# A change to a kernel

A Trainium2 kernel in raw Bass. Each change is traced through the code before it is run; then its result is given, and at the end why.

## The inputs

From the reference program:

~~~python
kernel_name = 'mk_xattn_ffn_d1_seqx_r4_0aba3b'
~~~

The reference program's inputs, by name, type and shape:

~~~text
x: float32 [32, 128, 256]
ctx_1024: float32 [32, 128, 256]
L0_xattn_Wq: float32 [256, 256]
L0_xattn_bq: float32 [256]
L0_xattn_Wk: float32 [256, 256]
L0_xattn_bk: float32 [256]
L0_xattn_Wv: float32 [256, 256]
L0_xattn_bv: float32 [256]
L0_xattn_Wd: float32 [256, 256]
L0_xattn_bd: float32 [256]
L0_ffn_w_red: float32 [256, 16]
L0_ffn_wg: float32 [8, 16]
L0_ffn_W1: float32 [8, 256, 512]
L0_ffn_b1: float32 [8, 512]
L0_ffn_W2: float32 [8, 512, 256]
L0_ffn_b2: float32 [8, 256]
~~~

## The kernel

This version passes the check below. Parts that the changes do not touch are left out, as marked.

~~~python
import concourse.bass as bass
from concourse import mybir
from contextlib import ExitStack
P = 128
C = 256
NH = 16
HD = C // NH
NT = 32
NTOK = NT * P
NE = 8
HID = 512
NG = 16
KC = C // P
KH = HID // P
NS = NT + NE - 1
# ... lines 16 to 25 stand in the diff
NB = P // NH
NC_ = NB // 2
NG_ = NH
W3 = 3 * HD
XR = 14
XC = 4
CR = 5
RB = 6
YR = 4
# ... lines 35 to 43 left out
LAST = NT + 9
FIRST = NT + 2
HOLD = NT - CR
ROUTE = R1 + 7
SLOTS_AT = {t: (t - FIRST,) for t in range(FIRST, LAST + 1)}
NEXT = LAST + 1 - FIRST
# ... lines 50 to 65 stand in the diff
    return 0 <= s < NS
def build(nc, x, xc, wkvT, wqT, wdT, Wd, bkvq, bd, bd_col, w_redT, wgT_in, wg, W1b, W2, b2, out):
    f32, bf16, i32 = mybir.dt.float32, mybir.dt.bfloat16, mybir.dt.int32
    ALU, ACT, AX = mybir.AluOpType, mybir.ActivationFunctionType, mybir.AxisListType.X
    qkv_scr = nc.dram_tensor("qkv_scr", [NT // 2, P, NH, 2, W3], f32, kind="Internal").ap()
    row_scr = nc.dram_tensor("row_scr", [NTOK, ROW], f32, kind="Internal").ap()
    es = ExitStack()
    with es:
        def sb(name, shape, dt=f32):
            return es.enter_context(nc.sbuf_tensor(name, shape, dt))
        S = {n: es.enter_context(nc.semaphore(n)) for n in SEMS}
# ... lines 77 to 80 left out
        wA = sb("wA", [P, KC * (3 * C + NL)])
        wT = wA[:, :].rearrange("p (a n) -> p a n", a=KC)
        wD = sb("wD", [P, KC, EXT])
        gate = wT[:, :, 3 * C:3 * C + NL]
        bqkv = sb("bqkv", [P, 3, C])
        bdb = sb("bdb", [P, EXT])
        ones = sb("ones", [P, P], bf16)
        ident = sb("ident", [P, P])
        mask4 = sb("mask4", [P, NC_])
# ... lines 90 to 104 left out
        xt = sb("xt", [P, XR, EXT])
        qsum = sb("qsum", [P, KC])
        qkv = [sb(f"qkv{k}", [P, NH, 2, W3]) for k in range(2)]
        ql = [sb(f"ql{k}", [P, NH, 2, W3]) for k in range(2)]
        pad = sb("pad", [P, 3, 4 * C])
        x0 = sb("x0", [P, 2 * NH * P])[:, :]
        kx = x0[:, 0:2 * NG_ * NC_ * HD].rearrange("p (k n) -> p k n", k=2)
        cp = [sb(f"cp{k}", [P, KC, P]) for k in range(2)]
        ax = sb("ax", [P, NG_ * NC_ * HD])
        a2 = [sb(f"a2{k}", [P, C]) for k in range(2)]
        mx = sb("mx", [P, NH])
        sm = sb("sm", [P, NH])
# ... lines 117 to 129 stand in the diff
            return es.enter_context(nc.psum_tensor(name, [P, 512], f32))
        bT, bQ, bKV, bO, bY, bA, bL, bX = (bank(n) for n in ("bT", "bQ", "bKV", "bO", "bY", "bA", "bL", "bX"))
        lg = bL[:, 0:C].rearrange("p (g j) -> p g j", g=NH)
        pr = bX[:, 0:C]
        def fl(t):
            return t[:, :, :].rearrange("p a b -> p (a b)")
        x1 = fl(pad)
# ... lines 137 to 144 left out
        nr2, nrm, nri = (sb(n, [P, NE]) for n in ("nr2", "nrm", "nri"))
# ... lines 146 to 149 left out
        oh = sb("oh", [P, NT, NE], bf16)
        idg = sb("idg", [P, NSP], i32)
        ids = sb("ids", [P, NSP], i32)
        texp = sb("texp", [P, NSP], i32)
        ohe = oh[:, :, :].rearrange("p n e -> p e n")
        ohe_a = oh[:, 0:R1, :].rearrange("p n e -> p e n")
# ... lines 156 to 172 left out
        selr = [x0[:, 1152 * k:1152 * (k + 1)].bitcast(bf16).rearrange("p (r n) -> p r n", n=SELR)[:, :, 0:NH2]
                for k in range(2)]
        selk = [x0[:, 2304 + 720 * k:3024 + 720 * k].bitcast(bf16)[:, 0:3 * S2P * NH2]
# ... lines 176 to 183 left out
        ig = [sb(f"ig{k}", [P, 1], i32) for k in range(RB)]
        isc = [sb(f"isc{k}", [P, 1], i32) for k in range(YR)]
        gr = [r0[:, k * ROW:(k + 1) * ROW] for k in range(RB)]
        yo = [r0[:, RB * ROW + k * C:RB * ROW + (k + 1) * C] for k in range(YR)]
        w1s = [r1[:, k * W1W:(k + 1) * W1W] for k in range(2)]
        hT = [wA[:, k * HID:(k + 1) * HID].rearrange("p (k c) -> p k c", k=KH) for k in range(2)]
        gT = [wA[:, 2 * HID + k * C:2 * HID + (k + 1) * C].rearrange("p (a c) -> p a c", a=KC) for k in range(2)]
# ... lines 191 to 196 stand in the diff
            return in_.unsqueeze(2).broadcast_to((P, NG_, NC_, HD))
        def quarter(t):
            return t.rearrange("p (g c i) -> p g c i", g=NG_, c=NC_)
        mask_k = mask4[:, :].unsqueeze(1).unsqueeze(3).broadcast_to((P, NG_, NC_, HD))
        def sync_setup(eng):
            eng.dma_start(wT[:, :, 2 * C:3 * C], wqT).then_inc(S["ld_wq"], 16)
            eng.dma_start(wT[:, :, 0:2 * C], wkvT).then_inc(S["ld_wkv"], 16)
            eng.dma_start(bqkv[:, :, :].rearrange("p k c -> p (k c)"), bkvq.broadcast_to((P, 3 * C))
                          ).then_inc(S["ld_b"], 16)
        def sync_setup_output(eng):
            eng.dma_start(wst, Wd.rearrange("(a p) c -> p a c", p=P)).then_inc(S["ld_wo"], 16)
            eng.dma_start(wD[:, :, 0:C], wdT).then_inc(S["ld_wd"], 16)
            eng.dma_start(bdb[:, 0:C], bd.rearrange("(o n) -> o n", o=1).broadcast_to((P, C))).then_inc(S["ld_bd"], 16)
# ... lines 210 to 216 left out
        def sync_x(eng, n):
            if n < NT:
                if n >= XR:
                    eng.wait_ge(S["x2"], n - XR + 2)
                eng.dma_start(xt[:, n % XR:n % XR + 2, 0:C], x[n // 2]).then_inc(S[f"ld_x{n // 2 % 3}"], 16)
        def sync_xc(eng, c):
            if c < NT:
                if c >= XC:
                    eng.wait_ge(S["qq"], c - XC + 2)
                eng.dma_start(xcT[:, c % XC:c % XC + 2, :, :], xc[c // 2]).then_inc(S[f"ld_c{c // 2 % 2}"], 16)
        def sync_inputs(eng):
            eng.wait_ge(S["ld_xx"], 16)
            sync_xc(eng, 2)
            sync_x(eng, 2)
            eng.wait_ge(S["ld_x0"], 16)
            sync_setup_output(eng)
            sync_x(eng, 4)
        def sync_row(eng, g):
            if live(g):
                eng.wait_ge(S["nb"], g + 1)
                eng.wait_ge(S["score"], g + 1)
                eng.dma_start(row_scr[g * P:(g + 1) * P, :], cat[g % CR][:, 0:ROW]).then_inc(S[f"st_r{g % CR}"], 16)
        def sync_attention(eng):
            sync_inputs(eng)
            for t in range(LAST + 2):
                p = t // 2
                if live(t) and t % 2 == 1:
# ... lines 244 to 249 stand in the diff
                    if p > 1:
                        eng.wait_ge(S["kx"], t - 3)
                        eng.wait_ge(S["pad"], t - 3)
                    for h in range(2):
# ... lines 254 to 260 stand in the diff
                m = t - B2_IN
                if 0 <= m < B2_PARTS:
                    if m == 0:
                        eng.wait_ge(S["gxs"], 1)
                    h = NE * C // B2_PARTS
                    eng.dma_start(b2b[:, m * h:(m + 1) * h], b2.rearrange("e c -> (e c)").rearrange("(o n) -> o n", o=1)
                                  [:, m * h:(m + 1) * h].broadcast_to((P, h))).then_inc(S["ld_b2"], 16)
# ... lines 268 to 278 stand in the diff
            eng.affine_select(out=ident[:, :], in_=ident[:, :], compare_op=ALU.not_equal, fill=1.0,
                              base=0, pattern=[[-1, P]], channel_multiplier=1).then_inc(S["ident"], 1)
            eng.iota(io_r1[:, :], [[1, P]], base=0, channel_multiplier=0, allow_small_or_imprecise_dtypes=True)
            eng.iota(io_k1[:, :], [[P, NSP]], base=0, channel_multiplier=0,
                     allow_small_or_imprecise_dtypes=True).then_inc(S["iotas"], 1)
# ... lines 284 to 305 left out
        def pool_context(eng, a):
            if live(a):
# ... lines 308 to 311 left out
                if a > 1:
                    eng.wait_ge(S["kv"], a - 1)
                for k in range(KC):
                    i_ = eng.tensor_copy(cp[a % 2][:, k, :].rearrange("p (e c h g) -> p e c h g", e=2, c=NC_, h=2),
                                         xcT[:, a % XC, KC + k, :].rearrange("p (h c e g) -> p e c h g", e=2, c=NC_, h=2))
                i_.then_inc(S["cp"], 1)
        def pool_attention(eng):
            for t in range(-1, LAST + 1):
                n, v, w, d, z = t + 1, t - 2, t - 8, t - 9, t - 5
                if t == -1:
                    pool_norm(eng)
                    pool_context(eng, 0)
                if live(n) or live(d):
                    if live(n):
# ... lines 326 to 338 stand in the diff
                    pool_constants(eng)
                if live(z):
                    if z == 0:
                        eng.wait_ge(S["mask4"], 1)
                    eng.wait_ge(S[f"ld_q{z // 2 % 2}"], (z // 4 + 1) * 32)
                    if z > 1:
                        eng.wait_ge(S["qk"], z - 1)
                    if z == 1:
                        eng.wait_ge(S["gx"], 1)
                    if 0 <= t - ROUTE - 1 < len(PIECES):
                        done, count = PIECES[t - ROUTE - 1]
                        eng.wait_ge(S[done], count)
                    eng.tensor_tensor(quarter(kx[:, z % 2, :]), spread(ql[z // 2 % 2][:, :, z % 2, 0:HD]), mask_k,
                                      ALU.mult).then_inc(S["kx"], 1)
                if t == FIRST:
                    pool_ffn(eng, 0)
                if live(v):
# ... lines 356 to 358 left out
                    eng.wait_ge(S["qad"], v + 1)
                    eng.tensor_tensor(xt[:, v % XR, :], xt[:, v % XR, :], bdb[:, :], ALU.add).then_inc(S["xb"], 1)
                if live(w):
                    eng.wait_ge(S["gm"], w + 1)
                    eng.tensor_scalar(glog[:, w, :], cat[w % CR][:, C:C + NE], gm[:, :], None,
                                      ALU.add).then_inc(S["gsub"], 1)
# ... lines 365 to 367 left out
        def pool_ffn(eng, s):
# ... lines 369 to 371 left out
            if slotted(c):
# ... lines 373 to 375 left out
                eng.tensor_copy(isc[k][:, :], (idg if c < S1 else ids)[:, c:c + 1]).then_inc(S["isc"], 1)
                eng.wait_ge(S["isc"], c + 1)
                eng.wait_ge(S["yo"], c + 1)
# ... lines 379 to 382 left out
        def pool_gather(eng, a):
            if a == 0:
                eng.wait_ge(S["idg_a"], 1)
                for k in range(CR):
                    eng.wait_ge(S[f"st_r{k}"], len(range(k, R1, CR)) * 16)
            if a == S1:
                eng.wait_ge(S["idg"], 1)
                eng.wait_ge(S["ids"], 1)
                for k in range(CR):
                    eng.wait_ge(S[f"st_r{k}"], len(range(k, NT, CR)) * 16)
            if slotted(a):
                k = a % RB
                if a >= RB:
                    eng.wait_ge(S[f"gat{k}"], a // RB * 16)
                eng.tensor_copy(ig[k][:, :], idg[:, a:a + 1]).then_inc(S["ig"], 1)
                eng.wait_ge(S["ig"], a + 1)
                if a >= RB:
                    eng.wait_ge(S["yo"], a + 1 - RB)
# ... lines 401 to 407 left out
        def vector_setup(eng):
            eng.memset(pad[:, :, :], 0.0).then_inc(S["pad0"], 1)
            eng.wait_ge(S["iotas"], 1)
            for wide, row, n in ((io_r, io_r1, P), (io_k, io_k1, NSP)):
                eng.tensor_copy(wide[:, :, :], row[:, :].unsqueeze(2).broadcast_to((P, n, NT // 2))
                                ).then_inc(S["wide"], 1)
            eng.wait_ge(S["ld_g"], 16)
            eng.tensor_tensor(wgs, wgb, wgb, ALU.mult).then_inc(S["gsq"], 1)
            eng.wait_ge(S["gsq"], 1)
            eng.tensor_reduce(nr2[:, :], wgs.rearrange("p (e g) -> p e g", e=NE), AX,
                              ALU.add).then_inc(S["nr2"], 1)
            eng.wait_ge(S["nr2"], 1)
            eng.tensor_scalar(nrm[:, :], nr2[:, :], 1e-8, None, ALU.max).then_inc(S["nmax"], 1)
            eng.wait_ge(S["wqs"], 1)
            eng.tensor_tensor(wT[:, :, 2 * C:3 * C], wT[:, :, 2 * C:3 * C],
                              bX[:, 0:C].unsqueeze(1).broadcast_to((P, KC, C)), ALU.add).then_inc(S["wTq"], 1)
            eng.wait_ge(S["ld_gr"], 16)
            eng.tensor_reduce(wsum[:, :], wrT, AX, ALU.add, negate=True).then_inc(S["ctr0"], 1)
            eng.wait_ge(S["ctr0"], 1)
            eng.scalar_tensor_tensor(wrc[0:NG, :, :].rearrange("p a c -> p (a c)"), wsum[:, :].broadcast_to((NG, C)),
                                     1.0 / C, wrT, ALU.mult, ALU.add).then_inc(S["ctr"], 1)
            eng.wait_ge(S["gpow"], 1)
            eng.wait_ge(S["gmm"], 1)
            eng.tensor_tensor(gate[:, :, 0:NE], bY[:, C:C + KC * NE].rearrange("p (a e) -> p a e", a=KC),
                              nri[:, :].unsqueeze(1).broadcast_to((P, KC, NE)), ALU.mult).then_inc(S["gate"], 1)
            eng.wait_ge(S["ident"], 1)
            eng.tensor_reduce(mask4[:, :], ident[:, :].rearrange("p (x c) -> p c x", c=NC_), AX,
# ... lines 435 to 468 stand in the diff
                eng.wait_ge(S["ld_b"], 16)
            if a > 3:
                eng.wait_ge(S[f"st_q{a // 2 % 2}"], a // 4 * 16)
            eng.tensor_tensor(record(a)[:, 0:3:2, :, :], bKV[:, :].rearrange("p (w x c) -> p w x c", w=2, c=HD),
                              bqkv[:, 0:2, :].rearrange("p w (x c) -> p w x c", c=HD), ALU.add).then_inc(S["kvad"], 1)
        def vector_q(eng, a):
            eng.wait_ge(S["qq"], a + 1)
            eng.wait_ge(S["rs"], a + 1)
            eng.scalar_tensor_tensor(record(a)[:, 1, :, :], bQ[:, 0:C].rearrange("p (x c) -> p x c", c=HD),
                                     cat[(a - 10) % CR][:, RX:RX + 1],
                                     bqkv[:, 2, :].rearrange("p (x c) -> p x c", c=HD), ALU.mult, ALU.add)
            if a >= XR:
                eng.wait_ge(S["x2"], a - XR + 1)
            eng.tensor_copy(xt[:, a % XR, C:EXT], bQ[:, C:EXT]).then_inc(S["qad"], 1)
# ... lines 483 to 491 stand in the diff
                    eng.tensor_copy(bdb[:, C:EXT], bY[:, 304:304 + NL])
                    eng.tensor_copy(wD[:, :, C:EXT], bY[:, 320:320 + KC * NL].rearrange("p (a e) -> p a e", a=KC)
                                    ).then_inc(S["gxs"], 1)
                if live(s0):
                    eng.wait_ge(S["qk"], s0 + 1)
                    eng.tensor_reduce(mx[:, :], lg, AX, ALU.max).then_inc(S["mx"], 1)
                    eng.wait_ge(S["mx"], s0 + 1)
                    eng.tensor_tensor(lg, lg, mx[:, :].unsqueeze(2).broadcast_to((P, NH, NH)),
                                      ALU.subtract).then_inc(S["lsub"], 1)
                if t == ROUTE + 7:
                    vector_early(eng, 7)
                if live(s1) and t < STEADY:
                    expand(eng, s1)
                if live(s0) and t < STEADY:
                    normed(eng, s0)
                if live(w):
                    eng.wait_ge(S["wd"], w + 1)
                    eng.wait_ge(S["xb"], w + 1)
                    if w >= CR:
                        eng.wait_ge(S[f"st_r{w % CR}"], w // CR * 16)
                    eng.tensor_tensor(cat[w % CR][:, 0:EXT], bY[:, 0:EXT], xt[:, w % XR, :],
                                      ALU.add).then_inc(S["x2"], 1)
                    eng.wait_ge(S["x2"], w + 1)
                    if w > 0:
                        eng.wait_ge(S["gsub"], w)
                    eng.tensor_reduce(gm[:, :], cat[w % CR][:, C:C + NE], AX, ALU.max,
# ... lines 518 to 523 stand in the diff
                    vector_q(eng, a)
                if live(s0) and t >= STEADY:
                    normed(eng, s0)
                if t >= NT + 8:
                    vector_late(eng, t - NT - 8)
                for s in SLOTS_AT.get(t, ()):
                    vector_weights(eng, s)
                    if live(s1 + 1) and t + 1 >= STEADY:
                        expand(eng, s1 + 1)
                    vector_turned(eng, s)
                    vector_down(eng, s)
        def record(a):
            return qkv[a // 2 % 2][:, :, a % 2, :].rearrange("p x (w c) -> p w x c", c=HD)
        def vector_early(eng, part):
            def after(i_):
                rv_a[0] += 1
                i_.then_inc(S["rv_a"], 1)
                eng.wait_ge(S["rv_a"], rv_a[0])
            if part == 0:
                eng.wait_ge(S["const"], 1)
                eng.wait_ge(S["wide"], 2)
                eng.wait_ge(S["gsub"], R1)
                after(eng.scalar_tensor_tensor(key_a, glog[:, 0:R1, :], 0.0, io_e[:, 0:R1, :], ALU.is_ge, ALU.mult))
                after(eng.tensor_reduce(top_a, key_a, AX, ALU.max))
                eng.tensor_tensor(oh[:, 0:R1, :], key_a, top_a.unsqueeze(2).broadcast_to((P, R1, NE)),
                                  ALU.is_equal).then_inc(S["oh_a"], 1)
            if part == 1:
                eng.wait_ge(S["cnt_a"], 1)
                after(eng.tensor_tensor_scan(inc_a.rearrange("p e n -> p (e n)"),
                                             seg_a[:, :, :].rearrange("p e n -> p (e n)"),
                                             bY[:, EXT:EXT + NE * R1], 0.0, ALU.mult, ALU.add))
                eng.tensor_copy(pre_a, bA[:, C:C + NE * R1].rearrange("p (e n) -> p e n", e=NE)
                                ).then_inc(S["cnt_r"], 1)
                after(eng.scalar_tensor_tensor(gtm_a, inc_a[:, :, R1 - 1:R1].broadcast_to((P, NE, R1)), 1.0 - P,
# ... lines 558 to 571 left out
            if part == 4:
# ... lines 573 to 579 left out
                eng.tensor_scalar(texp[:, 0:S1], tsum_a, float(NE - 1), None, ALU.min).then_inc(S["texp_a"], 1)
            if part in (5, 6):
                k = part - 5
                n = slice(k * NH1, (k + 1) * NH1)
                eng.tensor_tensor(selr_a[k], io_r[:, :, 0:NH1], posr_a[:, n].unsqueeze(1)
                                  .broadcast_to((P, P, NH1)), ALU.is_equal).then_inc(S["selr_a"], 1)
                after(eng.tensor_tensor(selk_a[k][:, 0, :, :], io_k[:, 0:S1, 0:NH1],
                                        posk_a[:, n].unsqueeze(1).broadcast_to((P, S1, NH1)), ALU.is_equal))
                eng.tensor_scalar(selk_a[k][:, 1, :, :], selk_a[k][:, 0, :, :], pid[:, :], None,
                                  ALU.mult).then_inc(S["selp_a"], 1)
# ... lines 590 to 600 left out
        def vector_late(eng, part):
# ... lines 602 to 635 left out
            if part in (3, 4):
                k = part - 3
                n = slice(k * NH2, (k + 1) * NH2)
                eng.tensor_tensor(selr[k], io_r[:, :, :], posr[:, n].unsqueeze(1).broadcast_to((P, P, NH2)),
                                  ALU.is_equal).then_inc(S["selr"], 1)
                after(eng.tensor_tensor(selk[k][:, 0, :, :], io_k[:, 0:S2P, :],
                                        posk[:, n].unsqueeze(1).broadcast_to((P, S2P, NH2)), ALU.is_equal))
                eng.tensor_scalar(selk[k][:, 1, :, :], selk[k][:, 0, :, :], pid[:, :], None,
                                  ALU.mult).then_inc(S["selp"], 1)
                eng.tensor_tensor(selk[k][:, 2, :, :], selk[k][:, 0, :, :],
                                  io_n[:, n].unsqueeze(1).broadcast_to((P, S2P, NH2)),
                                  ALU.mult).then_inc(S["selk"], 1)
            if part == 5:
# ... lines 649 to 651 left out
                eng.tensor_scalar(texp[:, S1:NS], tsum, float(NE - 1), None, ALU.min).then_inc(S["texp"], 1)
                eng.wait_ge(S["invmm"], 1)
                after(eng.tensor_copy(inv2, bO[:, S2P:S2P + S2]))
                eng.scalar_tensor_tensor(idg[:, S1:NS], bO[:, 2 * S2P:2 * S2P + S2], float(P), inv2, ALU.mult,
                                         ALU.add).then_inc(S["idg"], 1)
                after(eng.scalar_tensor_tensor(inv, bO[:, 2 * S2P:2 * S2P + S2], float(P), inv2, ALU.mult, ALU.add))
                after(eng.tensor_scalar(emp, bO[:, 0:S2], -float(NTOK), float(NTOK), ALU.mult, ALU.add))
                eng.tensor_tensor(ids[:, S1:NS], emp, inv, ALU.add).then_inc(S["ids"], 1)
# ... lines 660 to 662 left out
        def vector_weights(eng, s):
# ... lines 664 to 667 left out
            if n == S1:
                eng.wait_ge(S["texp"], 1)
            if slotted(n):
                ex = eng.value_load(texp[0:1, n:n + 1], min_val=0, max_val=NE - 1)
                if n > 1:
                    eng.wait_ge(S["gel"], n - 1)
                eng.tensor_scalar(w1s[n % 2], w1f[:, bass.ds(ex * W1W, W1W)], 1.0, None,
                                  ALU.mult).then_inc(S["w1s"], 1)
        def vector_turned(eng, s):
            n = s - 1
            if slotted(n):
                eng.wait_ge(S["gtr"], n + 1)
                if n > 1:
                    eng.wait_ge(S["up"], n - 1)
                eng.tensor_copy(gT[n % 2][:, :, :], bT[:, 0:C].rearrange("p (a c) -> p a c", a=KC)).then_inc(S["gT"], 1)
        def vector_down(eng, s):
            b = s - 3
            if b == 0:
                eng.wait_ge(S["ld_b2"], 16 * B2_PARTS)
# ... lines 687 to 693 stand in the diff
                if b >= YR:
                    eng.wait_ge(S[f"sca{k}"], b // YR * 16)
# ... lines 696 to 715 stand in the diff
            eng.dma_start(xcT[:, 0, :, :], xc[0][:, 0, :, :]).then_inc(S["ld_cc"], 16)
            eng.dma_start(xt[:, 0, 0:C], x[0][:, 0, :]).then_inc(S["ld_xx"], 16)
            eng.dma_start(wrT, w_redT).then_inc(S["ld_gr"], 16)
            with nc.allow_non_contiguous_dma("wg transposed, 128 elements"):
                eng.dma_start(wgT[:, :], wgT_in).then_inc(S["ld_gt"], 16)
            eng.wait_ge(S["filled"], 2)
# ... lines 722 to 742 stand in the diff
                        eng.wait_ge(S["pvo"], z - 2)
                    if z == 0:
                        eng.wait_ge(S["pad0"], 1)
                    for h in range(2):
                        n = slice(64 * h, 64 * (h + 1))
                        i_ = eng.activation(pad[n, z % 3, :].rearrange("p (k g h d) -> p k g h d", k=2, g=NG_, h=2)
# ... lines 749 to 766 stand in the diff
                        eng.wait_ge(S["wd"], s1)
                    eng.activation(oT[:, :, :].rearrange("p m (i b) -> p m i b", i=NH),
                                   bO[:, 0:C].rearrange("p (m b i) -> p m i b", m=KC, i=NH),
                                   ACT.Copy).then_inc(S["oT"], 1)
                for s in SLOTS_AT.get(t, ()):
                    scalar_rows(eng, s)
                    if t != FIRST + 2:
# ... lines 774 to 797 stand in the diff
                k = n % RB
                eng.wait_ge(S[f"gat{k}"], (n // RB + 1) * 16)
                if n > 1:
                    eng.wait_ge(S["gtr"], n - 1)
                eng.activation(xg[n % 2], gr[k][:, 0:C], ACT.Identity, bias=gr[k][:, NB_:NB_ + 1],
                               scale=gr[k][:, RS:RS + 1]).then_inc(S["xg"], 1)
        def scalar_ffn(eng, s):
            a = s - 2
            if slotted(a):
                eng.wait_ge(S["up"], a + 1)
                if a > 1:
                    eng.wait_ge(S["down"], a - 1)
                for k in range(KH):
                    i_ = eng.activation(hT[a % 2][:, k, :], bH[a % 2][:, k * P:(k + 1) * P], ACT.Gelu,
                                        bias=w1s[a % 2][:, KC * HID + k:KC * HID + k + 1])
                i_.then_inc(S["gel"], 1)
        def fill(eng, n, bank_=bX):
            for _ in range(n):
                eng.transpose(bank_[:, 0:P], ident[:, :], ident[:, :])
        def tensor_setup(eng):
# ... lines 818 to 820 left out
            fill(eng, 4, bA)
        def tensor_means(eng):
            eng.wait_ge(S["ld_wq"], 16)
            for k in range(KC):
                i_ = eng.matmul(bX[:, 0:C], mean, wT[:, k, 2 * C:3 * C], start=(k == 0), stop=(k == KC - 1))
            i_.then_inc(S["wqs"], 1)
        def tensor_weights(eng):
            eng.wait_ge(S["ctr"], 1)
            eng.wait_ge(S["ld_gt"], 16)
            for k in range(KC):
                i_ = eng.matmul(bY[:, C + k * NE:C + (k + 1) * NE], wrc[0:NG, k, :], wgT[:, :], start=True, stop=True)
            i_.then_inc(S["gmm"], 1)
        def tensor_kv(eng, a):
            if a > 0:
                eng.wait_ge(S["kvad"], a)
# ... lines 836 to 842 left out
            for k in range(KC):
                i_ = eng.matmul(bKV[:, C:2 * C], cp[a % 2][:, k, :], wT[:, k, C:2 * C], start=(k == 0),
                                stop=(k == KC - 1))
            i_.then_inc(S["kv"], 1)
        def logits(eng, out_, stat, moving):
            for q in range(2):
                for m in range(KC):
                    for r in range(4):
                        g = 8 * q + 4 * m + r
                        i_ = eng.matmul(out_[32 * r:32 * (r + 1), m * P:(m + 1) * P]
# ... lines 853 to 856 left out
        def values(eng, out_, stat, moving):
            for q in range(2):
                for m in range(KC):
                    for r in range(4):
                        g = 8 * q + 4 * m + r
                        i_ = eng.matmul(out_[32 * r:32 * (r + 1), m * P + q * 64:m * P + (q + 1) * 64],
# ... lines 863 to 866 left out
        def tensor_attention(eng):
            for t in range(LAST + 1):
                a, s0, s1, w = t, t - 6, t - 7, t - 8
                if t < 8:
                    tensor_project(eng, a)
                if live(s0):
                    eng.wait_ge(S["kx"], s0 + 1)
                    eng.wait_ge(S["pad"], s0 + 1)
                    if s0 > 0:
                        eng.wait_ge(S["exp"], s0)
                    logits(eng, bL, pad[:, s0 % 3, 0:2 * C], kx[:, s0 % 2, :]).then_inc(S["qk"], 1)
                if t == ROUTE + 2:
                    eng.wait_ge(S["cnt_r"], 1)
                if t == ROUTE + 7:
                    tensor_inverse_a(eng)
                if live(s1) and t < STEADY:
# ... lines 883 to 885 left out
                if live(w):
                    if w > 0:
                        eng.wait_ge(S["x2"], w)
                    else:
                        eng.wait_ge(S["gxs"], 1)
                        eng.wait_ge(S["ld_wd"], 16)
                    eng.wait_ge(S["oT"], w + 1)
                    for k in range(KC):
                        i_ = eng.matmul(bY[:, 0:EXT], oT[:, k, :], wD[:, k, :], start=(k == 0), stop=(k == KC - 1))
                    i_.then_inc(S["wd"], 1)
# ... lines 896 to 902 stand in the diff
                if live(s1):
                    if s1 > 0:
                        eng.wait_ge(S["oT"], s1)
                    values(eng, bO, pad[:, s1 % 3, 2 * C:4 * C], ax[:, :]).then_inc(S["pvo"], 1)
                slots = SLOTS_AT.get(t, ())
                for s in slots:
                    tensor_up(eng, s)
                    if live(s1 + 1) and t + 1 >= STEADY:
# ... lines 911 to 915 left out
                if t < 7:
                    fill(eng, 3, bA)
                if t == NT + 8:
                    tensor_counts(eng)
        def tensor_project(eng, a):
            tensor_kv(eng, a)
            if a > 0:
                eng.wait_ge(S["qad"], a)
            else:
                tensor_weights(eng)
                eng.wait_ge(S["gate"], 1)
                eng.wait_ge(S["wTq"], 1)
            for k in range(KC):
                i_ = eng.matmul(bQ[:, 0:EXT], xcT[:, a % XC, k, :], wT[:, k, 2 * C:3 * C + NL], start=(k == 0),
                                stop=(k == KC - 1))
            i_.then_inc(S["qq"], 1)
            if a == 1:
                tensor_gate(eng)
# ... lines 934 to 940 stand in the diff
        def tensor_gate(eng):
            eng.wait_ge(S["ld_bc"], 16)
            eng.wait_ge(S["ld_wo"], 16)
            for k in range(KC):
                eng.matmul(bY[:, 304:304 + NL], bdm[:, k, :], gate[:, k, :], start=(k == 0), stop=(k == KC - 1))
            for c in range(KC):
                for k in range(KC):
                    i_ = eng.matmul(bY[:, 320 + c * NL:320 + (c + 1) * NL], wst[:, k, c * P:(c + 1) * P], gate[:, k, :],
                                    start=(k == 0), stop=(k == KC - 1))
            i_.then_inc(S["gx"], 1)
        def tensor_counts_a(eng):
            eng.wait_ge(S["oh_a"], 1)
            eng.wait_ge(S["const"], 1)
            eng.matmul(bA[:, C:C + NE * R1], tri[:, :], ohe_a, start=True, stop=True)
            eng.matmul(bY[:, EXT:EXT + NE * R1], ones[:, :], ohe_a, start=True, stop=True).then_inc(S["cnt_a"], 1)
        def tensor_inverse_a(eng):
            eng.wait_ge(S["kvad"], NT)
            for n in range(R1):
                k = n // NH1
                if n % NH1 == 0:
                    eng.wait_ge(S["selk_a"], k + 1)
                i_ = eng.matmul(bKV[:, 0:2 * S1], selr_a[k][:, :, n % NH1],
                                selk_a[k][:, 1:3, :, n % NH1].rearrange("p w k -> p (w k)"),
                                start=(n == 0), stop=(n == R1 - 1))
            i_.then_inc(S["invmm_a"], 1)
# ... lines 966 to 972 stand in the diff
            eng.wait_ge(S["oT"], NT)
            for n in range(NT):
                k = n // NH2
                if n % NH2 == 0:
                    eng.wait_ge(S["selk"], k + 1)
                i_ = eng.matmul(bO[:, 0:3 * S2P], selr[k][:, :, n % NH2],
                                selk[k][:, :, :, n % NH2].rearrange("p w k -> p (w k)"),
                                start=(n == 0), stop=(n == NT - 1))
            i_.then_inc(S["invmm"], 1)
        def tensor_up(eng, s):
            a = s - 2
            if slotted(a):
                if a == 0:
                    eng.wait_ge(S["idg_a"], 1)
                if a == 1:
                    eng.wait_ge(S["exp"], NT)
                if a > 1:
                    eng.wait_ge(S["gel"], a - 1)
                eng.wait_ge(S["w1s"], a + 1)
                eng.wait_ge(S["gT"], a + 1)
                for k in range(KH):
                    for c in range(KC):
                        i_ = eng.matmul(bH[a % 2][:, k * P:(k + 1) * P],
                                        w1s[a % 2][:, c * HID + k * P:c * HID + (k + 1) * P],
                                        gT[a % 2][:, c, :], start=(c == 0), stop=(c == KC - 1))
                i_.then_inc(S["up"], 1)
        def tensor_rows(eng, s):
            n = s - 1
            if slotted(n):
                eng.wait_ge(S["xg"], n + 1)
                if n > 0:
                    eng.wait_ge(S["gT"], n)
                for k in range(KC):
                    i_ = eng.transpose(bT[:, k * P:(k + 1) * P], xg[n % 2][:, k * P:(k + 1) * P], ident[:, :])
                i_.then_inc(S["gtr"], 1)
        def tensor_down(eng, s):
# ... lines 1009 to 1012 left out
            if b == S1:
                eng.wait_ge(S["texp"], 1)
            if slotted(b):
                eb = eng.value_load(texp[0:1, b:b + 1], min_val=0, max_val=NE - 1)
                if b > 0:
                    eng.wait_ge(S["yb"], b)
                else:
                    eng.wait_ge(S["qad"], NT)
                eng.wait_ge(S["gel"], b + 1)
                for k in range(KH):
                    i_ = eng.matmul(bQ[:, 0:C], hT[b % 2][:, k, :],
                                    w2[:, bass.ds(eb * (KH * C) + k * C, C)],
                                    start=(k == 0), stop=(k == KH - 1))
                i_.then_inc(S["down"], 1)
        rv_a, rv = [0], [0]
# ... lines 1028 to 1064 left out
def laid_out(inputs, np):
    def blocks(w, n):
        return w.reshape(n, P, -1).transpose(1, 0, 2)
# ... lines 1068 to 1105 left out
~~~

## The check

Each version is built for the chip and then run in the instruction-level simulator with its race detector on. The run must end, and the outputs must be finite and agree with the reference within bounds. A version can fail by a data race, a semaphore race, a deadlock, NaN or inf, wrong values, a read of memory that it has not written, or a refusal by the build. The simulator fills memory that was never written with NaN and refuses most reads of bytes that still belong to an earlier tile.

## Change 1, to the kernel above

~~~diff
--- before.py
+++ after.py
@@ -16,10 +16,9 @@
 NSP = NS + 1
 NL = NE + 1
 EXT = C + NL
-SC = EXT
-NB_ = EXT + 1
-RS = EXT + 2
-ROW = EXT + 3
+NB_ = EXT
+RS = EXT + 1
+ROW = EXT + 2
 RX = ROW
 EPS = 1e-5
 W1W = KC * HID + KH
@@ -50,16 +49,16 @@
 MATRIX_AT = (22, 24, 26, 27, 28, 29, 30, 31, 32, 32, 33, 33, 34, 34, 35, 35)
 B2_IN = 32
 B2_PARTS = 4
-SHARE = 1
 STEADY = FIRST + 2
+BLOCKS_STEADY, BLOCKS_ROUTING = 3, 4
 SELR = NH2 + 2
 PIECES = (("oh_a", 1), ("rv_a", 5), ("rv_a", 10), ("rv_a", 13), ("texp_a", 1), ("selk_a", 1), ("taken_a", 1))
 SEMS = ("ld_xx ld_cc ld_x0 ld_x1 ld_x2 ld_c0 ld_c1 st_q0 st_q1 ld_q0 ld_q1 st_r0 st_r1 st_r2 st_r3 st_r4 ld_wq ld_wkv ld_wd ld_wo ld_g ld_gr ld_gt ld_b ld_bd "
         "ld_bc ld_w1 ld_w2 ld_b2 filled ident iotas const cp mask4 pad0 nmax gpow ctr0 ctr gmm gate gx gxs "
-        "wqs wTq gsq nr2 wide qq kv kvad qad xb kx pad qk mx lsub exp sm rsm norm tr_a ax0 ax pvo oT wd x2 nb gm gsub "
-        "scaled score nm0 va0 va1 ve rs oh cnt rv selr selp selk invmm texp idg ids ig isc yo yb "
+        "wqs wTq gsq nr2 wide qq kv kvad qad xb kx pad qk mx lsub exp sm rsm norm tr_a axv axs pvo oT wd x2 nb gm gsub "
+        "scaled score st0 va0 va1 ve rs oh cnt rv selr selp selk invmm texp idg ids ig isc yo yb "
         "oh_a cnt_a cnt_r rv_a selr_a selp_a selk_a invmm_a texp_a idg_a taken_a "
-        "gat0 gat1 gat2 gat3 gat4 gat5 xg sca0 sca1 sca2 sca3 w1s gT rsc up gtr gel down").split()
+        "gat0 gat1 gat2 gat3 gat4 gat5 xg sca0 sca1 sca2 sca3 w1s gT gsum rsc up gtr gel down").split()
 def live(t):
     return 0 <= t < NT
 def slotted(s):
@@ -117,13 +116,12 @@
         rsm = sb("rsm", [P, NH])
         oT = sb("oT", [P, KC, P])
         cat = [sb(f"cat{k}", [P, ROW + 1]) for k in range(CR)]
-        junk = sb("junk", [P, 2, C])
-        nm = sb("nm", [P, 1])
-        va = sb("va", [P, 2])
+        junk = sb("junk", [P, C])
+        stat = sb("stat", [P, 6])
+        va = sb("va", [P, 3])
         ve = sb("ve", [P, 2])
         half2 = sb("half2", [P, 2])
         gm = sb("gm", [P, 1])
-        ge = sb("ge", [P, NE])
         glog = sb("glog", [P, NT, NE])
         gsc = sb("gsc", [P, CR, NE])
         def bank(name):
@@ -191,6 +189,7 @@
         xg = [r0[:, RB * ROW + (YR + 1 + k) * C:RB * ROW + (YR + 2 + k) * C] for k in range(2)]
         yb = [r0[:, RB * ROW + YR * C:RB * ROW + (YR + 1) * C], r1[:, 2 * W1W:2 * W1W + C]]
         held = sb("held", [P, 2])
+        gsum = [sb(f"gsum{k}", [P, 1])[:, :] for k in range(2)]
         rsc = [sb(f"rsc{k}", [P, 1])[:, :] for k in range(2)]
         bH = [bKV, bL]
         def spread(in_):
@@ -244,6 +243,8 @@
                     eng.wait_ge(S["qad"], t + 1)
                     eng.dma_start(qkv_scr[p], qkv[p % 2][:, :, :, :]).then_inc(S[f"st_q{p % 2}"], 16)
                     sync_xc(eng, t + 3)
+                    if t < 8:
+                        sync_x(eng, t + 5)
                 sync_row(eng, t - 10)
                 if live(t) and t % 2 == 1:
                     eng.wait_ge(S[f"st_q{p % 2}"], (p // 2 + 1) * 16)
@@ -254,7 +255,8 @@
                         eng.dma_start(ql[p % 2][64 * h:64 * (h + 1), :, :, :],
                                       qkv_scr[p].rearrange("(h c g) x w d -> h x c g (w d)", h=2, c=NC_)[h]
                                       ).then_inc(S[f"ld_q{p % 2}"], 16)
-                    sync_x(eng, t + 5)
+                    if t > 8:
+                        sync_x(eng, t + 5)
                 for m in range(2 * NE):
                     if MATRIX_AT[m] == t:
                         expert(eng, m)
@@ -268,11 +270,10 @@
         def pool_setup(eng):
             eng.memset(ident[:, :], 0.0).then_inc(S["filled"], 1)
             eng.memset(mean, -1.0 / C)
-            eng.memset(gate[:, :, NE:NL], -1.0 / C)
+            eng.memset(gate[:, :, NE:NL], -C ** -1.5)
             eng.memset(half[:, :], -0.5)
             eng.memset(half2[:, :], -0.5)
             eng.memset(half8[:, :], -0.5)
-            eng.memset(nm[:, :], 0.0)
             eng.memset(va[:, :], 0.0)
             eng.memset(ve[:, :], 1.0).then_inc(S["filled"], 1)
             eng.wait_ge(S["filled"], 1)
@@ -326,13 +327,13 @@
                         eng.wait_ge(S["va0"], n + 1)
                     if live(d):
                         eng.wait_ge(S["va1"], d + 1)
-                    eng.tensor_scalar(ve[:, :], va[:, :], 1.0 / C, EPS, ALU.mult, ALU.add).then_inc(S["ve"], 1)
+                    eng.tensor_scalar(ve[:, :], va[:, 1:3], EPS, None, ALU.add).then_inc(S["ve"], 1)
                     eng.wait_ge(S["ve"], t + 2)
                     eng.tensor_tensor(cat[d % CR][:, RS:RX + 1], ve[:, :], half2[:, :], ALU.pow).then_inc(S["rs"], 1)
                 if live(d):
                     eng.wait_ge(S["rs"], t + 2)
-                    eng.tensor_tensor(cat[d % CR][:, NB_:NB_ + 1], cat[d % CR][:, EXT - 1:EXT],
-                                      cat[d % CR][:, RS:RS + 1], ALU.mult).then_inc(S["nb"], 1)
+                    eng.tensor_scalar(cat[d % CR][:, NB_:NB_ + 1], cat[d % CR][:, EXT - 1:EXT],
+                                      cat[d % CR][:, RS:RS + 1], C ** 0.5, ALU.mult, ALU.mult).then_inc(S["nb"], 1)
                 if t >= 0:
                     pool_context(eng, t + 1)
                 if t == 0:
@@ -435,34 +436,54 @@
                               ALU.add).then_inc(S["mask4"], 1)
         def shared(s1):
             return s1 + 7 < STEADY
-        def scalar_blocks(s1):
+        def blocks(s1):
             if not shared(s1):
                 return 0
-            return SHARE + 1 if ROUTE <= s1 + 7 < ROUTE + 7 else SHARE
+            return BLOCKS_ROUTING if s1 + 7 >= ROUTE else BLOCKS_STEADY
+        def by_vector(s1):
+            return sum(1 for s in range(s1 + 1) if blocks(s) < NC_)
+        def by_scalar(s1):
+            return sum(1 for s in range(s1 + 1) if blocks(s) > 0)
         def expand(eng, s1):
-            b = scalar_blocks(s1)
-            eng.wait_ge(S["tr_a"], s1 + 1)
-            if s1 > 0:
-                eng.wait_ge(S["pvo"], s1)
-            else:
-                eng.wait_ge(S["mask4"], 1)
-            eng.tensor_tensor(quarter(ax[:, :])[:, :, b:, :],
-                              bA[:, 0:C].rearrange("p (g i) -> p g i", g=NG_).unsqueeze(2)
-                              .broadcast_to((P, NG_, NC_ - b, HD)),
-                              mask4[:, b:].unsqueeze(1).unsqueeze(3).broadcast_to((P, NG_, NC_ - b, HD)),
-                              ALU.mult).then_inc(S["ax0" if b > 0 else "ax"], 1)
+            b = blocks(s1)
+            if b < NC_:
+                eng.wait_ge(S["tr_a"], s1 + 1)
+                if s1 > 0:
+                    eng.wait_ge(S["pvo"], s1)
+                else:
+                    eng.wait_ge(S["mask4"], 1)
+                eng.tensor_tensor(quarter(ax[:, :])[:, :, b:, :],
+                                  bA[:, 0:C].rearrange("p (g i) -> p g i", g=NG_).unsqueeze(2)
+                                  .broadcast_to((P, NG_, NC_ - b, HD)),
+                                  mask4[:, b:].unsqueeze(1).unsqueeze(3).broadcast_to((P, NG_, NC_ - b, HD)),
+                                  ALU.mult).then_inc(S["axv"], 1)
         def normed(eng, s0):
             eng.wait_ge(S["exp"], s0 + 1)
-            eng.tensor_reduce(sm[:, :], pr.rearrange("p (g j) -> p g j", g=NH), AX, ALU.add).then_inc(S["sm"], 1)
+            eng.tensor_reduce(sm[:, :].rearrange("p (r c) -> p r c", c=NC_),
+                              pr.rearrange("p (r j c) -> p r c j", j=NH, c=NC_), AX, ALU.add).then_inc(S["sm"], 1)
             eng.wait_ge(S["sm"], s0 + 1)
             eng.reciprocal(rsm[:, :], sm[:, :]).then_inc(S["rsm"], 1)
             if s0 > 1:
                 eng.wait_ge(S["tr_a"], s0 - 1)
             eng.wait_ge(S["rsm"], s0 + 1)
-            eng.tensor_tensor(a2[s0 % 2][:, :].rearrange("p (m e j c) -> p m c e j", m=KC, e=2, j=NH),
-                              pr.rearrange("p (m c e j) -> p m c e j", m=KC, c=NC_, e=2),
-                              rsm[:, :].rearrange("p (m c e) -> p m c e", m=KC, c=NC_).unsqueeze(4)
-                              .broadcast_to((P, KC, NC_, 2, NH)), ALU.mult).then_inc(S["norm"], 1)
+            eng.tensor_tensor(a2[s0 % 2][:, :].rearrange("p (r j c) -> p r j c", j=NH, c=NC_),
+                              pr.rearrange("p (r j c) -> p r j c", j=NH, c=NC_),
+                              rsm[:, :].rearrange("p (r c) -> p r c", c=NC_).unsqueeze(2)
+                              .broadcast_to((P, NC_, NH, NC_)), ALU.mult).then_inc(S["norm"], 1)
+        def vector_stats(eng, n):
+            if n == 0:
+                eng.wait_ge(S["ld_xx"], 16)
+            elif n == 1:
+                eng.wait_ge(S["ld_x0"], 16)
+            else:
+                eng.wait_ge(S[f"ld_x{n // 2 % 3}"], (n // 6 + 1) * 16)
+            if n > 0:
+                eng.wait_ge(S["va0"], n)
+            eng.bn_stats(stat[:, :], xt[:, n % XR, 0:C]).then_inc(S["st0"], 1)
+            if n > 0:
+                eng.wait_ge(S["rs"], n)
+            eng.wait_ge(S["st0"], n + 1)
+            eng.bn_aggr(va[:, 0:2], stat[:, :]).then_inc(S["va0"], 1)
         def vector_kv(eng, a):
             eng.wait_ge(S["kv"], a + 1)
             if a == 0:
@@ -483,9 +504,13 @@
         def vector_attention(eng):
             for t in range(LAST + 1):
                 a, s0, s1, w = t, t - 6, t - 7, t - 8
+                if t == 0:
+                    vector_stats(eng, 0)
+                    vector_stats(eng, 1)
                 if t < 7:
                     vector_kv(eng, a)
                     vector_q(eng, a)
+                    vector_stats(eng, t + 2)
                 if a == 1:
                     eng.wait_ge(S["gx"], 1)
                     eng.wait_ge(S["ld_bd"], 16)
@@ -518,6 +543,8 @@
                                       negate=True).then_inc(S["gm"], 1)
                 if live(a) and t >= 7:
                     vector_kv(eng, a)
+                    if live(a + 2):
+                        vector_stats(eng, a + 2)
                 if ROUTE <= t < ROUTE + 7:
                     vector_early(eng, t - ROUTE)
                 if live(a) and t >= 7:
@@ -687,7 +714,9 @@
             if slotted(b):
                 k = b % YR
                 eb = eng.value_load(texp[0:1, b:b + 1], min_val=0, max_val=NE - 1)
-                eng.reciprocal(rsc[b % 2], gr[b % RB][:, SC:SC + 1]).then_inc(S["rsc"], 1)
+                eng.tensor_reduce(gsum[b % 2], gr[b % RB][:, C:C + NE], AX, ALU.add).then_inc(S["gsum"], 1)
+                eng.wait_ge(S["gsum"], b + 1)
+                eng.reciprocal(rsc[b % 2], gsum[b % 2]).then_inc(S["rsc"], 1)
                 eng.wait_ge(S["down"], b + 1)
                 eng.tensor_tensor(yb[b % 2], bQ[:, 0:C], b2b[:, bass.ds(eb * C, C)], ALU.add).then_inc(S["yb"], 1)
                 eng.wait_ge(S["yb"], b + 1)
@@ -696,20 +725,10 @@
                 eng.wait_ge(S["rsc"], b + 1)
                 eng.scalar_tensor_tensor(yo[k], yb[b % 2], rsc[b % 2], gr[b % RB][:, 0:C],
                                          ALU.mult, ALU.add).then_inc(S["yo"], 1)
-        def moments(eng, k, w, in_):
-            if k + (0, 10)[w] > 0:
-                eng.wait_ge(S["rs"], k + (0, 10)[w])
-            if w == 0:
-                eng.activation(junk[:, 0, :], in_, ACT.Identity, scale=-1.0 / C,
-                               accum_out=nm[:, :]).then_inc(S["nm0"], 1)
-                eng.wait_ge(S["nm0"], k + 1)
-            eng.activation(junk[:, w, :], in_, ACT.Square, bias=nm[:, :] if w == 0 else cat[k % CR][:, EXT - 1:EXT],
-                           accum_out=va[:, 1 - w:2 - w]).then_inc(S[f"va{w}"], 1)
-        def scalar_ahead(eng, t):
-            n = t + 2
-            if live(n):
-                eng.wait_ge(S[f"ld_x{n // 2 % 3}"], (n // 6 + 1) * 16)
-                moments(eng, n, 0, xt[:, n % XR, 0:C])
+        def moments(eng, w):
+            eng.wait_ge(S["rs"], w + 10)
+            eng.activation(junk[:, :], cat[w % CR][:, 0:C], ACT.Square, bias=cat[w % CR][:, EXT - 1:EXT],
+                           scale=C ** -0.5, accum_out=va[:, 2:3]).then_inc(S["va1"], 1)
         def scalar_attention(eng):
             eng.dma_start(wgb, wg.rearrange("e g -> (e g)").rearrange("(o n) -> o n", o=1)
                           .broadcast_to((P, NE * NG))).then_inc(S["ld_g"], 16)
@@ -722,21 +741,17 @@
             eng.activation(warm[:, 0:1], half[:, :], ACT.Exp)
             eng.dma_start(xcT[:, 1, :, :], xc[0][:, 1, :, :]).then_inc(S["ld_c0"], 16)
             eng.dma_start(xt[:, 1, 0:C], x[0][:, 1, :]).then_inc(S["ld_x0"], 16)
-            for t in range(-2, LAST + 1):
+            for t in range(LAST + 1):
                 a, z, s0, s1, w, d = t, t - 5, t - 6, t - 7, t - 8, t - 9
-                if t == -2:
-                    eng.wait_ge(S["ld_xx"], 16)
-                    moments(eng, 0, 0, xt[:, 0, 0:C])
-                if t == -1:
-                    eng.wait_ge(S["ld_x0"], 16)
-                    moments(eng, 1, 0, xt[:, 1, 0:C])
-                if 0 <= t < 8:
-                    scalar_ahead(eng, t)
                 if live(s0):
                     eng.wait_ge(S["lsub"], s0 + 1)
                     if s0 > 0:
                         eng.wait_ge(S["norm"], s0)
-                    eng.activation(pr, bL[:, 0:C], ACT.Exp, scale=HD ** -0.5).then_inc(S["exp"], 1)
+                    eng.activation(pr.rearrange("p (m e j c) -> p m c e j", m=KC, e=2, j=NH),
+                                   bL[:, 0:C].rearrange("p (m c e j) -> p m c e j", m=KC, c=NC_, e=2),
+                                   ACT.Exp, scale=HD ** -0.5).then_inc(S["exp"], 1)
+                if live(s1) and shared(s1):
+                    scalar_expand(eng, s1)
                 if live(z):
                     eng.wait_ge(S[f"ld_q{z // 2 % 2}"], (z // 4 + 1) * 32)
                     if z > 2:
@@ -749,18 +764,14 @@
                                             [:, :, :, h, :], ql[z // 2 % 2][n, :, z % 2, HD:W3]
                                             .rearrange("p g (k d) -> p k g d", k=2), ACT.Copy)
                     i_.then_inc(S["pad"], 1)
-                if live(d):
-                    scalar_row(eng, t, d)
-                if live(s1) and shared(s1):
-                    scalar_expand(eng, s1)
-                if t >= 8:
-                    scalar_ahead(eng, t)
                 if t == FIRST + 3:
                     for s in SLOTS_AT[FIRST + 2]:
                         scalar_ffn(eng, s)
                 if live(w):
                     eng.wait_ge(S["gm"], w + 1)
-                    moments(eng, w, 1, cat[w % CR][:, 0:C])
+                    moments(eng, w)
+                if live(d):
+                    scalar_row(eng, t, d)
                 if live(s1):
                     eng.wait_ge(S["pvo"], s1 + 1)
                     if s1 > 0:
@@ -774,24 +785,26 @@
                         scalar_ffn(eng, s)
             eng.wait_ge(S["scaled"], CR)
             for d in range(HOLD, NT):
-                eng.activation(ge[:, :], gsc[:, d - HOLD, :], ACT.Exp,
-                               accum_out=cat[d % CR][:, SC:SC + 1]).then_inc(S["score"], 1)
+                eng.activation(cat[d % CR][:, C:C + NE], gsc[:, d - HOLD, :], ACT.Exp).then_inc(S["score"], 1)
                 eng.wait_ge(S["score"], d + 1)
         def scalar_row(eng, t, d):
             eng.wait_ge(S["rs"], t + 2)
             r = cat[d % CR][:, RS:RS + 1]
             eng.wait_ge(S["gsub"], d + 1)
             if d < HOLD:
-                eng.activation(ge[:, :], glog[:, d, :], ACT.Exp, scale=r,
-                               accum_out=cat[d % CR][:, SC:SC + 1]).then_inc(S["score"], 1)
+                eng.activation(cat[d % CR][:, C:C + NE], glog[:, d, :], ACT.Exp, scale=r).then_inc(S["score"], 1)
             else:
                 eng.activation(gsc[:, d - HOLD, :], glog[:, d, :], ACT.Copy, scale=r).then_inc(S["scaled"], 1)
         def scalar_expand(eng, s1):
-            eng.wait_ge(S["ax0"], s1 + 1)
-            for b in range(scalar_blocks(s1)):
+            eng.wait_ge(S["tr_a"], s1 + 1)
+            if s1 > 0:
+                eng.wait_ge(S["pvo"], s1)
+            else:
+                eng.wait_ge(S["mask4"], 1)
+            for b in range(blocks(s1)):
                 i_ = eng.activation(quarter(ax[:, :])[:, :, b, :], bA[:, 0:C].rearrange("p (g i) -> p g i", g=NG_),
                                     ACT.Copy, scale=mask4[:, b:b + 1])
-            i_.then_inc(S["ax"], 1)
+            i_.then_inc(S["axs"], 1)
         def scalar_rows(eng, s):
             n = s - 1
             if slotted(n):
@@ -896,7 +909,8 @@
                 if live(a) and t >= 8:
                     tensor_project(eng, a)
                 if live(s1):
-                    eng.wait_ge(S["ax"], s1 + 1)
+                    eng.wait_ge(S["axv"], by_vector(s1))
+                    eng.wait_ge(S["axs"], by_scalar(s1))
                 if t == ROUTE + 1:
                     eng.wait_ge(S["x2"], w + 1)
                     tensor_counts_a(eng)
@@ -934,7 +948,8 @@
         def tensor_turn(eng, t, s1):
             eng.wait_ge(S["norm"], s1 + 1)
             if s1 > 0:
-                eng.wait_ge(S["ax"], s1)
+                eng.wait_ge(S["axv"], by_vector(s1 - 1))
+                eng.wait_ge(S["axs"], by_scalar(s1 - 1))
             for k in range(KC):
                 i_ = eng.transpose(bA[:, k * P:(k + 1) * P], a2[s1 % 2][:, k * P:(k + 1) * P], ident[:, :])
             i_.then_inc(S["tr_a"], 1)
@@ -966,7 +981,8 @@
         def tensor_counts(eng):
             eng.wait_ge(S["oh"], 1)
             eng.wait_ge(S["x2"], NT)
-            eng.wait_ge(S["ax"], NT)
+            eng.wait_ge(S["axv"], by_vector(NT - 1))
+            eng.wait_ge(S["axs"], by_scalar(NT - 1))
             eng.matmul(bY[:, 0:NT * NE], tri[:, :], ohe, start=True, stop=True)
             eng.matmul(bA[:, 0:NT * NE], ones[:, :], ohe, start=True, stop=True).then_inc(S["cnt"], 1)
         def tensor_inverse(eng):
~~~

### Trace

1. The hunks, in order.
- Constants: `SC` goes; `NB_`=264+1=265, `RS`=266, `ROW`=`RX`=267, with `EXT`=265. `cat` is 268 wide.
- `SHARE` becomes `BLOCKS_STEADY, BLOCKS_ROUTING = 3, 4`. Semaphores `ax0`/`ax` become `axv`/`axs`, `nm0` becomes `st0`, and `gsum` is added.
- Buffers: `junk` shrinks, `stat` [P,6] is added, `va` is [P,3], `nm` and `ge` go, and two `gsum` are added.
- Sync: `sync_x` moves earlier for t<8.
- Pool: the `gate` fill, the `ve` input slice and the `nb` scale change.
- Vector: `expand` is split, `normed` uses a new layout, and `vector_stats` and the `gsum` reduction are new.
- Scalar: first-norm moments are removed; `exp` gets a permuted output; `scalar_expand` and `scalar_row` move; scores go to `cat[:, C:C+NE]`.
- Tensor: waits on `axv`/`axs` through `by_vector`/`by_scalar`.

2. Mean scaling. The `gate` column becomes -C^-1.5, so `cat[:, 264]` carries -mean/16. `moments` computes (x/16 - mean/16)² summed, which is the variance. `nb` multiplies by `C ** 0.5`, giving -mean·rs. The dropped 1/C in `ve` agrees. This closes.

3. Scores over the gate logits. Does `scalar_row(d)` overwrite `cat[:, 256:264]` before its readers finish? Vector's `gm` and Pool's `gsub` read those columns. `gsub` waits for `gm`, and `scalar_row` has `eng.wait_ge(S["gsub"], d + 1)`. The held rows also passed that wait. Column 264 is not touched, and the row store waits for `score`. The gathered row then supplies eight exponentials; `gsum` adds them and the reciprocal waits for `gsum`. The old `accum_out` was the same sum. This closes.

4. Input loads. For t=1,3,5,7 the loads are n=6,8,10,12 and for t≥9 they are 14 on, so none is lost. Can two loads mix on one `ld_x`? Load 8 shares `ld_x1` with load 2. It is issued after `qad` reaches 4, and Vector ran `vector_stats(2)`, which waits for 16, before that. Load 6 follows Sync's own wait for `ld_x0` at 16. Load 14 shares with load 8, which `vector_stats(8)` consumed at t=6. This closes.

5. Statistics handshake. `vector_stats(n)` waits `rs` ≥ n before `bn_aggr`. Pool iteration t brings `rs` to t+2, so the value n comes from t=n-2, the iteration that consumed token n-1. Pool iteration t waits `va0` ≥ t+2, supplied by `vector_stats(t+1)`. For n=0 no wait is needed: Vector reached `gpow` and `ident`, which Pool makes after the memsets. `moments(0)` waits `rs` ≥ 10, that is Pool t=8, and Pool t=9 waits `va1` ≥ 1. The last, w=31, waits 41, reached at t=39. No cycle appears.

6. Which column holds which variance? `bn_aggr(va[:, 0:2], ...)` produces mean then variance, so `va[:, 1]` is the first-norm variance of token tile n. `moments` writes `accum_out=va[:, 2:3]`, the second-norm variance of tile w.
Pool then takes `va[:, 1:3]`: `ve[:, 0]` is the first-norm value and `ve[:, 1]` the second-norm value. It writes `cat[d % CR][:, RS:RX + 1]`, two columns in ascending order: `RS`=266 receives `ve[:, 0]`, and `RX`=267 receives `ve[:, 1]`.
In the old code `accum_out=va[:, 1 - w:2 - w]` put the second norm (w=1) in column 0, hence in `RS`, and the first in column 1, hence in `RX`. The readers have not changed: `vector_q` uses `RX` for the query, and `scalar_row`, `nb` and `xg` use `RS` for the FFN row. The two values are therefore exchanged.

7. First trip with numbers. At Pool t=-1, n=0 and d=-10, so the slot is `cat[0]`. `va[:, 2]` is still 0 from the memset, so `ve[:, 1]`=1e-5 and `RX`=1e-5^-0.5≈316. `vector_q(0)` reads `cat[(0 - 10) % 5]`, the same slot, and multiplies q by 316 in place of 1/std(x). This holds for a=0 to 9, since Pool t=8 still sees `va[:, 2]`=0. For a=10 on, q gets the second norm of tile a-10, an unrelated tile. At Pool t=9, `RS` for tile 0 gets the first norm of tile 10. `lsub` subtracts the row maximum before `exp`, so nothing overflows; the attention is finite and badly wrong. This follows on every schedule.

8. Split expansion. `expand` and `scalar_expand` now each wait `tr_a` ≥ s1+1 and `pvo` ≥ s1, and the old `ax0` chain is gone. In the steady range b=3: Scalar writes blocks 0 to 2 and Vector block 3 of `ax`, which are disjoint. In the routing range b=4 and Vector is skipped; `by_vector` skips it as well, so the counts match.
Both engines now read `bA[:, 0:C]` with no order between them. The Trainium skill's PSUM page says that ScalarE and VectorE reads of one bank and quadrant at the same time collide, reads against reads included. No bytes are both written and read here. Whether the detector counts an overlapping pair of reads is not fixed by the code, so this is a possible bank conflict, first met at t=7.

9. Softmax layout. `exp` writes pr as (m e j c) from (m c e j): 2·4·2·16=256. `normed` reads r=(m e)=4, j=16, c=4, and (r c) indexes `sm` in the reduce and `rsm` in the broadcast. `a2` keeps the layout it had before. `pr` is the only PSUM input of that multiply. This closes.

10. Scalar order. `scalar_expand` at t waits for `tensor_turn(s1)`, which follows logits(s0), whose `pad` came from Scalar at t-1. `moments(w)` at t waits for Pool t, which needs `va1` from Scalar t-1. `scalar_row` behind it waits for the same `rs`. No deadlock.

11. Weighing. The certain fault is the exchange of `RS` and `RX`, which spoils every query scale and FFN norm while leaving them finite. The unordered reads of `bA` come earlier in time and could be reported first if read pairs count as a bank conflict. The forecast is wrong values, with a bank conflict as the alternative.

Verdict before the run: it gives wrong values (chance of passing: 4 in 100).

### Result

The version failed with a data race.

~~~text
PsumBankConflict: PSUM bank conflict (core 0): Activation READ(bA) and the earlier DVE READ(bA) both use PSUM bank 5, partitions 0-31, and nothing orders them: the earlier instruction is DVE instruction #60 and engine Activation is only synchronized with DVE instructions through #59.
Prior Instruction I-1752 : DVE TensorTensor wait:S[mask4]>=1 out=[dt.float32@ax_set+48:[[1024, 128], [64, 16], [1, 16]]] in=[dt.float32@bA_set:[[512, 128], [1, 256]], dt.float32@mask4_set+3:[[4, 128], [0, 16], [1, 1], [0, 16]]] op=AluOpType.mult  update:S[axv]++1
Current Instruction I-4569 : ACT Activation wait:S[mask4]>=1 out=[dt.float32@ax_set:[[1024, 128], [64, 16], [1, 16]]] in=[dt.float32@bA_set:[[512, 128], [1, 256]], 0, dt.float32@mask4_set:[[4, 128], [1, 1]], 0] func=ActivationFunctionType.Copy 
~~~

## Trying a fix

Step 8 found this: Vector #60 and Activation both read `bA`, bank 5, at s1=0, and `mask4`, like `tr_a`, orders neither. `scalar_expand` must wait for `axv`, as it did for `ax0`. Steps 6 and 7 found `RS` and `RX` exchanged; the columns of `va` need reordering too.

~~~diff
--- before.py
+++ after.py
@@ -328,5 +328,5 @@
                     if live(d):
                         eng.wait_ge(S["va1"], d + 1)
-                    eng.tensor_scalar(ve[:, :], va[:, 1:3], EPS, None, ALU.add).then_inc(S["ve"], 1)
+                    eng.tensor_scalar(ve[:, :], va[:, 0:3:2], EPS, None, ALU.add).then_inc(S["ve"], 1)
                     eng.wait_ge(S["ve"], t + 2)
                     eng.tensor_tensor(cat[d % CR][:, RS:RX + 1], ve[:, :], half2[:, :], ALU.pow).then_inc(S["rs"], 1)
@@ -484,5 +484,5 @@
                 eng.wait_ge(S["rs"], n)
             eng.wait_ge(S["st0"], n + 1)
-            eng.bn_aggr(va[:, 0:2], stat[:, :]).then_inc(S["va0"], 1)
+            eng.bn_aggr(va[:, 1:3], stat[:, :]).then_inc(S["va0"], 1)
         def vector_kv(eng, a):
             eng.wait_ge(S["kv"], a + 1)
@@ -729,5 +729,5 @@
             eng.wait_ge(S["rs"], w + 10)
             eng.activation(junk[:, :], cat[w % CR][:, 0:C], ACT.Square, bias=cat[w % CR][:, EXT - 1:EXT],
-                           scale=C ** -0.5, accum_out=va[:, 2:3]).then_inc(S["va1"], 1)
+                           scale=C ** -0.5, accum_out=va[:, 0:1]).then_inc(S["va1"], 1)
         def scalar_attention(eng):
             eng.dma_start(wgb, wg.rearrange("e g -> (e g)").rearrange("(o n) -> o n", o=1)
@@ -802,4 +802,5 @@
             else:
                 eng.wait_ge(S["mask4"], 1)
+            eng.wait_ge(S["axv"], by_vector(s1))
             for b in range(blocks(s1)):
                 i_ = eng.activation(quarter(ax[:, :])[:, :, b, :], bA[:, 0:C].rearrange("p (g i) -> p g i", g=NG_),
~~~

Vector's block now completes before Scalar reads `bA`, and Tensor still waits for both before it rewrites the bank. Vector's `expand` precedes `normed` and needs only `lsub` behind it, so the new wait closes no cycle. The stepped slice takes the second-norm variance for `RS` and the first-norm variance for `RX`. The step of 2 stays inside `va`. What remains is a fault in the new statistics or score code that the early stop hid; a pass is likelier. Chance of passing: 82 in 100.

The patched version passed the check.

The pass confirms the patch as a whole; no run tested the `va` hunks alone, and the patched version was not run on a chip. The new wait cures the conflict and gives up the overlap of Scalar's and Vector's reads where both expand; with b=4 it adds no order beyond `tr_a`. The forecast says `expand` "needs only `lsub` behind it"; it also waits for `tr_a` and for `pvo` or `mask4`.

## Why change 1 failed

The deciding rule is in the message and on the Trainium skill's PSUM page: two engines must not use one bank and quadrant at once, reads against reads included. Before the change, Scalar's wait for `ax0` kept these reads apart. That page measured such reads raising `PSUM_COLLISION` and returning wrong data, so on a chip the data read would most likely be wrong whenever the two overlap.

The trace in hindsight. Step 8 found the pair and then discounted it: "Whether the detector counts an overlapping pair of reads is not fixed by the code". The page it cited makes read pairs collide, and that no byte is written is no defence. The removed `ax0` wait, printed in the diff, was the direct order between the reads.

Step 11 then ranked a value error, visible only when outputs are compared, above a conflict it had itself placed at t=7. The unordered pair is also certain from the code.

Steps 6 and 7 hold by the code: the `RS` and `RX` variances were exchanged. Wrong values from it were not seen in a run, because the conflict stopped the version first. In the patched version `bn_aggr` puts the first-norm variance in column 2 of `va`, `moments` puts the second in column 0, and `va[:, 0:3:2]` passes them on in the order that `RS` and `RX` need.

To carry over. When a change removes a wait between two of TensorE, ScalarE and VectorE, check whether both touch one PSUM bank and quadrant, reads included. If so, look for a wait, or a chain of waits, that still orders them.
